# A change to a kernel

A Trainium2 kernel in raw Bass. Each change is traced through the code before it is run; then its result is given, and at the end why.

## The inputs

From the reference program:

~~~python
kernel_name = 'mk_cond_resid_d2_seqx_r4_52c477'
_drawn_inputs = setup_inputs
def setup_inputs(seed: int=0):
    np.random.seed(seed)
    _w = jnp.asarray
    def _rec_inputs():
        import jax
        import jax.numpy as jnp
        _rk = jax.random.key(seed)
        x = -0.000125 + 0.9999 * jax.random.normal(jax.random.fold_in(_rk, 1), (8, 256, 1024), jnp.float32)
        _lenS = 256 - jax.random.randint(jax.random.fold_in(_rk, 7), (8,), 0, max(1, 256 // 4) + 1, jnp.int32)
        _lenS2 = 256 - jax.random.randint(jax.random.fold_in(_rk, 8), (8,), 0, max(1, 256 // 4) + 1, jnp.int32)
        itok_B_0_7 = jax.random.randint(jax.random.fold_in(_rk, 11), (8,), 0, 8, jnp.int32)
        itok_B_0_15 = jax.random.randint(jax.random.fold_in(_rk, 12), (8,), 0, 16, jnp.int32)
        return (x, itok_B_0_7, itok_B_0_15)
    x, itok_B_0_7, itok_B_0_15 = _rec_inputs()
    def _L0_cond_setup():
        import jax, jax.numpy as jnp
        import numpy as np
        TOP_K = 2
        LANG_BIAS = 5.0
        SCALING = 32.0 / 16.0
        LANGUAGE_PAD_ID = -1
        key = jax.random.key(seed)
        ks = jax.random.split(key, 6)
        B, T, D, O, E, R = (4, 512, 1024, 1024, 8, 16)
        x = jax.random.normal(ks[0], (B, T, D), dtype=jnp.float32)
        language_ids = jax.random.randint(ks[1], (B,), 0, E).astype(jnp.int64)
        W = jax.random.normal(ks[2], (O, D), dtype=jnp.float32) * (1.0 / np.sqrt(D))
        Wr = jax.random.normal(ks[3], (E, D), dtype=jnp.float32) * (1.0 / np.sqrt(D))
        A = jax.random.normal(ks[4], (E, R, D), dtype=jnp.float32) * (1.0 / np.sqrt(D))
        Bm = jax.random.normal(ks[5], (O, R), dtype=jnp.float32) * 0.0
        Bm = jnp.broadcast_to(Bm, (E, O, R)) + jax.random.normal(ks[5], (E, O, R), dtype=jnp.float32) * 0.02
        return {'x': x, 'language_ids': language_ids, 'W': W, 'Wr': Wr, 'A': A, 'B': Bm}
    _L0_cond_all = _L0_cond_setup()
    _L0_cond_in = {k: v for k, v in _L0_cond_all.items() if k in ('W', 'Wr', 'A', 'B')}
    del _L0_cond_all
    def _L1_cond_setup():
        import jax, jax.numpy as jnp
        import numpy as np
        MAX_LORAS = 16
        IN, OUT = (1024, 1024)
        B, S = (8, 512)
        key = jax.random.key(seed)
        k1, k2, k3 = jax.random.split(key, 3)
        x = jax.random.normal(k1, (B, S, IN), dtype=jnp.float32)
        adapter_ids = jax.random.randint(k2, (B,), 0, MAX_LORAS)
        weight = jax.random.normal(k3, (MAX_LORAS, OUT, IN), dtype=jnp.float32) * 0.02
        return {'x': x, 'adapter_ids': adapter_ids, 'weight': weight}
    _L1_cond_all = _L1_cond_setup()
    _L1_cond_in = {k: v for k, v in _L1_cond_all.items() if k in ('weight',)}
    del _L1_cond_all
    return {'x': x, 'itok_B_0_7': itok_B_0_7, 'itok_B_0_15': itok_B_0_15, 'L0_cond_W': _L0_cond_in['W'], 'L0_cond_Wr': _L0_cond_in['Wr'], 'L0_cond_A': _L0_cond_in['A'], 'L0_cond_B': _L0_cond_in['B'], 'L1_cond_weight': _L1_cond_in['weight']}
def setup_inputs(seed=0):
    import zlib
    import numpy as np
    out = dict(_drawn_inputs(seed))
    spreads = {}
    factors = {'L0_cond_Wr': 4.977}
    for name, (base, spread) in spreads.items():
        noise = np.random.default_rng([zlib.crc32(name.encode()), seed]).standard_normal(out[name].shape)
        drawn = base * np.exp(spread * noise) if base else spread * noise
        out[name] = jnp.asarray(drawn.astype(out[name].dtype))
    for name, factor in factors.items():
        out[name] = (out[name] * factor).astype(out[name].dtype)
    return out
~~~

## The kernel

This version passes the check below. Parts that the changes do not touch are left out, as marked.

~~~python
import concourse.bass as bass
from concourse import mybir
from contextlib import ExitStack
def cond_resid_kernel(nc, x, lang_ids, adapter_ids, w0, wr, a, b, w1, out):
    F32 = mybir.dt.float32
    F32R = mybir.dt.float32r
    I32 = mybir.dt.int32
    U32 = mybir.dt.uint32
    ALU = mybir.AluOpType
    ACT = mybir.ActivationFunctionType
    NB, T, D = x.shape
    E, R, _ = a.shape
    NA = w1.shape[0]
    P = 128
    Q = 4
    S = P // Q
    DQ = D // Q
    M = D // P
    HM = M // 2
    HALF = 512
    XT = HALF // P
    TT = T // P
    SPANS = NB * T // (2 * HALF)
    ER = E * R
    FC = ER + E
# ... lines 26 to 33 stand in the diff
    QUARTERS = ("11", "22", "21", "12")
    ADDED = ("11", "22", "12")
    def product_end(s, i, r=HM - 1):
        first = 16 * (7 * s + AT[i])
# ... lines 38 to 40 left out
    def x_item(s, h, t):
        return ("x", s, h, t)
    GROUPS = 3
    NW1 = NB * M
    L1_OUTS = NB * 2 * TT
    OUTS = 4
    KEPT = 4
    RAW = 3
# ... lines 49 to 56 stand in the diff
    for n in range(NW1):
        SLOT["w1", n] = (N_LOADS + n) % RAW if n < EARLY else (n - EARLY + RAW) % RAW1
    ALL_LOADS = LOADS + [("w1", n) for n in range(NW1)]
    TURN_AT = {item: k for k, item in enumerate(ALL_LOADS)}
    FILLS, BEFORE = {}, {}
    for s in range(RAW1):
# ... lines 63 to 69 stand in the diff
    for i in (5, 4, 3):
        PIECES += [("bd",)] if i == 4 else []
        PIECES += [("u", i, r) for r in range(HM)] + [("x", 0, i, k) for k in range(HM)]
    for i in ORDER:
        PIECES += [("x", 1, i, k) for k in range(HM)]
    PIECE_AT = {p: k for k, p in enumerate(PIECES)}
# ... lines 76 to 83 left out
    UNIT_AT = {u: n for n, u in enumerate(UNITS)}
    x_rows = x.rearrange("n t d -> (n t) d")
    out_rows = out.rearrange("n t d -> (n t) d")
    a_rows = a.rearrange("e r d -> (e r) d")
    w1_rows = w1.rearrange("n o i -> (n o) i")
    b_pairs = b.rearrange("(c e) (s k) r -> c s e (k r)", c=Q, s=S)
    x1_kept = nc.dram_tensor("x1_kept", [NB, P, M, T], F32, kind="Internal").ap()
    ctx = ExitStack()
    with ctx:
        def sb(name, shape, dt=F32):
            return ctx.enter_context(nc.sbuf_tensor(name, shape, dt))
        def sem(name):
            return ctx.enter_context(nc.semaphore(name))
        OP = HM * HALF
        W_SHAPE, X_SHAPE, RING_SHAPE = [P, 10 * OP], [P, M, D], [P, RING, HALF]
        with nc.sbuf_tensor("weights_f32", W_SHAPE, F32) as weights_f, \
                nc.sbuf_tensor("turned_w_f32", X_SHAPE, F32) as turned_wf, \
                nc.sbuf_tensor("tokens_f32", X_SHAPE, F32) as tokens_f, \
                nc.sbuf_tensor("ring_f32", RING_SHAPE, F32) as ring_f:
# ... lines 103 to 107 left out
        bT_hi, bT_lo = sb("bT_hi", [ER, D], F32R), sb("bT_lo", [ER, D], F32R)
        bd_hi, bd_lo = sb("bd_hi", [ER, HALF], F32R), sb("bd_lo", [ER, HALF], F32R)
        gT_hi, gT_lo = sb("gT_hi", [ER, 2, HALF], F32R), sb("gT_lo", [ER, 2, HALF], F32R)
        fac = sb("fac", [P, M, ER + S])
        raw = sb("raw", [P, RAW, D])
        stage = sb("stage", [P, 2, D])
        ident = sb("ident", [P, P])
# ... lines 115 to 120 left out
        GT = 2 * XT
# ... lines 122 to 130 left out
        banks = ctx.enter_context(nc.psum_tensor("banks", [P, 8, HALF], F32))
# ... lines 132 to 134 left out
        def u_whole(i, low):
            at = op_at(f"{i}{'hl'[low]}")
            return weights[:, at:at + OP].rearrange("p (r f) -> p r f", r=HM)
        def quarter_w(i, r, of=turned_wf):
# ... lines 139 to 143 left out
        early_hi = weights[:, op_at("7h"):op_at("7h") + 2 * OP].rearrange("p (m f) -> p m f", m=M)
        early_lo = weights[:, op_at("6h"):op_at("6h") + 2 * OP].rearrange("p (m f) -> p m f", m=M)
# ... lines 146 to 150 left out
        def quarter_x(h, m, of=tokens_f):
            return of[:, h * XT:(h + 1) * XT, m * P:(m + 1) * P]
        def half_x(h, t, last):
            return tokens_f[:, h * XT + t, last * HALF:(last + 1) * HALF]
# ... lines 155 to 157 left out
        def unit(s, i, k, low, of=ring):
            return of[:, UNIT_AT[s, i, k, low] % RING].rearrange("p (t f) -> p t f", t=XT)
        def x_part(s, i, k, low):
            if s == 0 and i in (1, 2):
                return (early_lo if low else early_hi)[:, (HM if i == 2 else 0) + k].rearrange("p (t f) -> p t f", t=XT)
            if low and i in (7, 5, 4, 3):
                return own_place(i, k, tokens)
            return unit(s, i, k, low)
# ... lines 166 to 181 stand in the diff
                return bd_sum, bd_hi[:], bd_lo[:]
            if kind == "u":
                _, i, r = p
                return s2_sum(r) if i == 6 else quarter_w(i, r), u_part(i, r, 0), u_part(i, r, 1)
            _, s, i, k = p
# ... lines 187 to 190 left out
            src = unit(s, i, k, 1, ring_f) if i == 6 else own_place(i, k, tokens_f)
            return src, x_part(s, i, k, 0), x_part(s, i, k, 1)
        def main_bank(s, r):
            return banks[:, (4 * s + r) % 8, :]
        def side_bank(s, r):
            return banks[:, (4 * s + 4 + r) % 8, :]
        def feature_bank(s, h, t):
            return (0 if s else 4) + 2 * h + t // 2
        def features_of(s, h):
            at = feature_bank(s, h, 0)
            return banks[:, at:at + 2, 0:2 * FC]
        def gT_ps(s):
            at = 0 if s else 4
            return banks[:, at:at + 2, :]
        def kept_slot(e):
            return stage[:].rearrange("p a (b f) -> p (a b) f", b=2)[:, e % KEPT]
        wr_raw = sums2[:, 0, 0:2 * P]
        spare = stage[:].rearrange("p s f -> p (s f)")
        h_all = spare[:, 0:GT * FC].rearrange("p (j f) -> p j f", j=GT)
        def scratch(k):
            at = GT * FC + k * GT * E
# ... lines 212 to 217 stand in the diff
        wr_zeroed = sem("wr_zeroed")
        consts = sem("consts")
        ones_added = sem("ones_added")
        transposed = sem("transposed")
        fac_done = sem("fac_done")
        setup = sem("setup")
        t1_done = sem("t1_done")
        t2_done = sem("t2_done")
# ... lines 226 to 232 left out
        hi_done = sem("hi_done")
        lo_done = sem("lo_done")
        steps = sem("steps")
        featured = sem("featured")
# ... lines 237 to 264 left out
        def featured_at(s, h, t):
            return GT * s + XT * h + t
        def w1_part(g, low):
            if g % GROUPS == 2:
                return turned_w[:, HM * low:HM * (low + 1)].rearrange("p s (m f) -> p (s m) f", m=2)
            at = 4 * OP * (g % GROUPS) + 2 * OP * low
            return weights[:, at:at + 2 * OP].rearrange("p (m f) -> p m f", m=M)
# ... lines 272 to 274 left out
        TURN_SLOT = [n % 2 if n < EARLY_TURNS else (n - EARLY_TURNS + 2) % W1_TURNS for n in range(NW1)]
        TURN_BEFORE = [max((k for k in range(n) if TURN_SLOT[k] == TURN_SLOT[n]), default=None) for n in range(NW1)]
        def w1_turn(n):
            at = 8 * OP + TURN_SLOT[n] * D
            return weights_f[:, at:at + D]
        def x1_place(row, low, of=tokens):
            at = (row % 2) * XT + (0 if low else 2)
            return of[:, at:at + 2]
        def x1_landed(row):
            if row == 0:
                return x1_place(row, 1, tokens_f)
            if row == 1:
                return turned_wf[:, HM:HM + 2]
# ... lines 288 to 290 left out
        def raw_tile(slot):
            return raw[:, slot] if slot < RAW else ring_f[:, 2 * (slot - RAW):2 * (slot - RAW) + 2]\
                .rearrange("p s f -> p (s f)")
        def l1_bank(o):
            return banks[:, (o + 4) % 8, :]
        block = ctx.enter_context(nc.Block())
        @block.sync
        def _(sp):
            def fill(item, rows):
                s = SLOT[item]
# ... lines 301 to 315 stand in the diff
                else:
                    fill(item, w0.rearrange("(q m s) d -> m s q d", m=M, s=S)[item[1]])
            def load_w1(n):
                item = ("w1", n)
                if BEFORE[item]:
                    sp.wait_ge(transposed, TURN_AT[BEFORE[item]] + 1)
# ... lines 322 to 327 stand in the diff
            ids = [sp.value_load(adapters[0:1, r:r + 1], min_val=0, max_val=NA - 1) for r in range(NB)]
            for n in range(NW1):
                load_w1(n)
        @block.gpsimd
        def _(pool):
            nc.gpsimd.memset(wr_raw, 0.0).then_inc(wr_zeroed, 1)
            nc.gpsimd.memset(ident[:], 0.0).then_inc(consts, 1)
            nc.gpsimd.iota(iota_i[:], [[1, E]], base=0, channel_multiplier=0).then_inc(consts, 1)
            pool.wait_ge(consts, 1)
            nc.gpsimd.affine_select(out=ident[:], in_=ident[:], compare_op=ALU.not_equal, fill=1.0, base=0,
                                    pattern=[[-1, P]], channel_multiplier=1).then_inc(consts, 1)
            pool.wait_ge(consts, 3)
            def add_ones(item):
                m = item[1] % M
                spot = raw_tile(SLOT[item]).rearrange("p (q j) -> p q j", q=Q)[:, :, m * S:(m + 1) * S]
# ... lines 343 to 351 stand in the diff
                a21, a22 = quarter_w(5, r), quarter_w(4, r)
                nc.gpsimd.tensor_tensor(a21, a21, a22, ALU.add).then_inc(s1_done, 1)
            for r in range(HM):
                make_s1(r)
            for n in range(NW1):
                add_ones(("w1", n))
        @block.vector
        def _(dve):
            def turn(item):
                src = raw_tile(SLOT[item])
                if item[0] == "w":
                    dve.wait_ge(ones_added, item[1] + 1)
                    dst = turned_wf[:, item[1]]
                else:
                    dve.wait_ge(raw_loaded[SLOT[item]], FILLS[item] * (Q * 16))
                if item[0] == "b":
                    dve.wait_ge(steps, product_end(0, 2))
# ... lines 369 to 384 stand in the diff
                    dve.wait_ge(s1_done, p[2] + 1)
                if p[0] == "u" and p[1] == 7:
                    dve.wait_ge(s2_done, p[2] + 1)
                if p[0] == "x" and p[2] == 3:
                    dve.wait_ge(t3_done, (p[1] + 1) * XT)
                _, high_part, low_part = sides(p)
                nc.vector.tensor_tensor(low_part, sides(p)[0], high_part.bitcast(F32), ALU.subtract).then_inc(lo_done, 1)
            def lows(kind, *which):
                for r in range(HM):
                    low((kind, *which, r))
            def make_t1(s, t):
                dve.wait_ge(transposed, TURN_AT[x_item(s, 1, t)] + 1)
                dve.wait_ge(featured, featured_at(s, 0, t) + 1)
                dve.wait_ge(lo_done, PIECE_AT[("x", 1, 1, HM - 1) if s else ("xt", t)] + 1)
                nc.vector.tensor_tensor(half_x(0, t, 0), half_x(1, t, 0), half_x(0, t, 0), ALU.subtract)\
                    .then_inc(t1_done, 1)
            def make_t2(s, k):
                if s == 0:
                    dve.wait_ge(t1_done, k + 1)
                    dst, b22, t1 = t2_early[:, :, k * P:(k + 1) * P], half_x(1, k, 1), half_x(0, k, 0)
                    b22, t1 = (v.rearrange("p (m f) -> p m f", m=HM) for v in (b22, t1))
                else:
                    dve.wait_ge(t1_done, 2 * XT)
                    dve.wait_ge(steps, k_end(*UNITS[UNIT_AT[1, 6, k, 1] - RING][0:3]))
                    dst, b22, t1 = unit(1, 6, k, 1, ring_f), quarter_x(1, HM + k), quarter_x(0, k)
                nc.vector.tensor_tensor(dst, b22, t1, ALU.subtract).then_inc(t2_done, 1)
            def make_t3(s, t):
                dve.wait_ge(featured, featured_at(s, 1, t) + 1)
                dve.wait_ge(t1_done, s * XT + t + 1)
                nc.vector.tensor_tensor(half_x(1, t, 0), half_x(1, t, 1), half_x(1, t, 0), ALU.subtract)\
                    .then_inc(t3_done, 1)
            def make_t4(s, k):
                dve.wait_ge(t2_done, s * HM + k + 1)
                if s == 0:
                    b21 = half_x(0, k, 1).rearrange("p (m f) -> p m f", m=HM)
# ... lines 420 to 422 left out
                nc.vector.tensor_tensor(b21, b21, t2, ALU.subtract).then_inc(t4_done, 1)
            def sum_bd():
                nc.vector.tensor_tensor(bd_sum, b_turned[:, 0:HALF], b_turned[:, HALF:D], ALU.subtract)\
                    .then_inc(bd_summed, 1)
            def make_s4(r):
                dve.wait_ge(s2_done, r + 1)
                a12 = quarter_w(3, r)
                nc.vector.tensor_tensor(a12, a12, s2_sum(r), ALU.subtract).then_inc(s4_done, 1)
# ... lines 431 to 436 stand in the diff
                dve.wait_ge(s3_done, r + 1)
                nc.vector.tensor_tensor(s2_sum(r), quarter_w(4, r), quarter_w(7, r), ALU.subtract).then_inc(s2_done, 1)
            def make_gates(s):
                at = lambda step: s * GATE_STEPS + step
                dve.wait_ge(h_copied, 2 * s + 2)
                nc.vector.tensor_tensor(
                    logits.rearrange("p (r t) e -> p r t e", t=TT),
                    h_all[:, :, ER:FC].rearrange("p (r t) e -> p r t e", t=TT),
                    bias[:, s * HM:(s + 1) * HM, :].unsqueeze(2).to_broadcast([P, HM, TT, E]),
                    ALU.add).then_inc(gate_steps, 1)
                dve.wait_ge(gate_steps, at(1))
# ... lines 448 to 451 left out
                dve.wait_ge(gate_steps, at(2))
                nc.vector.tensor_tensor(drop[:], top[:, :, 1], largest[:], ALU.subtract).then_inc(drop_ready, 1)
# ... lines 454 to 456 left out
                dve.wait_ge(gate_steps, at(3))
                nc.vector.tensor_copy(pick[:], top_i[:, :, 0:2]).then_inc(gate_steps, 1)
                dve.wait_ge(second_ready, s + 1)
                nc.vector.tensor_scalar(total[:], second[:], 1.0, None, ALU.add).then_inc(gate_steps, 1)
                dve.wait_ge(gate_steps, at(5))
# ... lines 462 to 465 left out
                dve.wait_ge(gate_steps, at(6))
# ... lines 467 to 469 left out
                dve.wait_ge(gate_steps, at(7))
# ... lines 471 to 474 left out
                dve.wait_ge(gate_steps, at(8))
                nc.vector.tensor_tensor(gates, hot1, hot2, ALU.add).then_inc(gate_steps, 1)
                dve.wait_ge(gate_steps, at(9))
                h = h_all[:, :, 0:ER].rearrange("p j (e r) -> p j e r", e=E)
                nc.vector.tensor_tensor(h, h, gates.unsqueeze(3).to_broadcast([P, GT, E, R]), ALU.mult)\
                    .then_inc(gate_steps, 1)
            def gT_low(s):
                dve.wait_ge(gT_hi_done, s + 1)
                nc.vector.tensor_tensor(gT_lo[:], gT_ps(s), gT_hi[:].bitcast(F32), ALU.subtract).then_inc(gT_done, 1)
            def add_p1(s, r):
                dve.wait_ge(steps, product_end(s, 2, r))
                dve.wait_ge(p1_copied, HM * s + r + 1)
                nc.vector.tensor_tensor(sums13[:, r], side_bank(s, r), sums13[:, r], ALU.add).then_inc(p1_added, 1)
            def add_up(s, quarter, r):
# ... lines 489 to 491 left out
                elif quarter == "22":
# ... lines 493 to 499 left out
                nc.vector.tensor_tensor(kept_slot(e), side_bank(s, r), part, ALU.add).then_inc(summed_up, 1)
            def x1_low(row):
                for j in range(2):
                    dve.wait_ge(x1_hi_done, 2 * row + j + 1)
                    nc.vector.tensor_tensor(x1_place(row, 1)[:, j], x1_landed(row)[:, j],
                                            x1_place(row, 0)[:, j].bitcast(F32), ALU.subtract).then_inc(x1_ready, 1)
            def turn_w1(n):
                item = ("w1", n)
                dve.wait_ge(ones_added, M + n + 1)
# ... lines 509 to 512 left out
                nc.vector.transpose(w1_turn(n).rearrange("p (m q s) -> p q m s", m=M, q=Q),
                                    raw_tile(SLOT[item]).rearrange("p (q m j) -> p q m j", q=Q, m=M))\
                    .then_inc(transposed, 1)
            def low_w1(n):
# ... lines 517 to 563 stand in the diff
            make_s3(0)
            make_s2(0)
            turn(("w", 5))
            low(("x", 0, 6, 3))
# ... lines 568 to 570 left out
            turn(("w", 6))
# ... lines 572 to 574 left out
            turn(("w", 7))
# ... lines 576 to 578 left out
            for t in range(XT):
# ... lines 580 to 590 left out
            turn(("b",))
# ... lines 592 to 595 left out
            def span(s):
# ... lines 597 to 611 left out
                else:
                    sum_bd()
                    for t in range(XT):
# ... lines 615 to 628 left out
                if s == 0:
                    for t in range(XT):
                        turn(x_item(1, 0, t))
# ... lines 632 to 641 left out
            turn(x_item(1, 1, 0))
            for r in range(HM):
                add_up(0, "12", r)
            for t in range(1, XT):
                turn(x_item(1, 1, t))
            low(("x", 1, 1, 2))
            low(("x", 1, 1, 3))
            for t in range(XT):
                make_t1(1, t)
            make_gates(1)
            for t in range(XT):
# ... lines 653 to 672 left out
            for n in range(10, NW1):
                turn_w1(n)
                low_w1(n - 1)
                if n > M + 2 and n % M == 2:
                    x1_low(n // M)
            low_w1(NW1 - 1)
        @block.scalar
        def _(act):
            act.wait_ge(wr_zeroed, 1)
            for c in range(Q):
                act.dma_start(wr_raw[c * S:c * S + E, :], wr[:, c * DQ:(c + 1) * DQ]).then_inc(wr_loaded, 16)
            act.dma_start(lang_i[:], lang_ids.partition_broadcast(P)).then_inc(lang_loaded, 16)
            act.dma_start(adapters[:], adapter_ids.unsqueeze(0)).then_inc(adapters_loaded, 16)
# ... lines 686 to 692 stand in the diff
                    act.wait_ge(transposed, TURN_AT["b",] + 1)
                elif kind == "bd":
                    act.wait_ge(bd_summed, 1)
                elif kind == "u":
                    _, i, r = p
                    if i == 6:
                        act.wait_ge(s2_done, r + 1)
                        act.wait_ge(steps, product_end(0, 1))
                    elif i == 7:
                        act.wait_ge(s3_done, r + 1)
                        act.wait_ge(steps, product_end(0, 1))
                    elif i == 5:
                        act.wait_ge(s1_done, r + 1)
                        act.wait_ge(steps, product_end(0, 2))
                    elif i == 4:
                        act.wait_ge(transposed, TURN_AT["w", HM + r] + 1)
                        act.wait_ge(t4_done, XT)
                    else:
                        act.wait_ge(s4_done, r + 1)
                        act.wait_ge(lo_done, PIECE_AT["bd",] + 1)
                else:
                    _, s, i, k = p
                    if i == 6:
                        act.wait_ge(t2_done, HM * s + k + 1)
                    elif i == 7:
                        act.wait_ge(t3_done, (s + 1) * XT)
                    elif i == 5:
                        act.wait_ge(t1_done, (s + 1) * XT)
                    elif i == 4:
                        act.wait_ge(t4_done, s * HM + (HM if s == 0 else k + 1))
                    else:
                        act.wait_ge(transposed, TURN_AT[x_item(s, 1 if i == 3 else 0, XT - 1)] + 1)
                    if UNIT_AT[s, i, k, 0] >= RING:
                        last = UNITS[UNIT_AT[s, i, k, 0] - RING]
                        act.wait_ge(steps, k_end(*last[0:3]))
                    if i in (1, 2):
                        last = UNITS[UNIT_AT[s, i, k, 1] - RING]
                        act.wait_ge(steps, k_end(*last[0:3]))
                nc.scalar.activation(sides(p)[1], sides(p)[0], ACT.Copy).then_inc(hi_done, 1)
            def highs(kind, *which):
                for r in range(HM):
                    high((kind, *which, r))
            def copy_h(s, h):
                act.wait_ge(featured, featured_at(s, h, XT - 1) + 1)
# ... lines 737 to 739 left out
                nc.scalar.activation(h_all[:, h * XT:(h + 1) * XT, :].rearrange("p (k i) f -> p k (i f)", i=2),
                                     features_of(s, h), ACT.Copy).then_inc(h_copied, 1)
# ... lines 742 to 744 left out
            def gT_high(s):
# ... lines 746 to 748 left out
                nc.scalar.activation(gT_hi[:], gT_ps(s), ACT.Copy).then_inc(gT_hi_done, 1)
            def copy_p1(s, r):
                act.wait_ge(steps, product_end(s, 1, r))
                if s:
                    act.wait_ge(summed_up, added_at(0, "22", r) + 1)
                nc.scalar.activation(sums13[:, r], main_bank(s, r), ACT.Copy).then_inc(p1_copied, 1)
            def copy_u2(s, r):
# ... lines 756 to 758 left out
                else:
                    act.wait_ge(s4_done, r + 1)
                    act.wait_ge(lo_done, PIECE_AT["u", 6, r] + 1)
                nc.scalar.activation(sums2[:, r], main_bank(s, r), ACT.Copy).then_inc(u2_copied, 1)
            def copy_u3(s, r):
                act.wait_ge(steps, product_end(s, 7, r))
                act.wait_ge(summed_up, added_at(s, "11", r) + 1)
                nc.scalar.activation(sums13[:, r], main_bank(s, r), ACT.Copy).then_inc(u3_copied, 1)
# ... lines 767 to 779 left out
            def copy_c21(s, r):
# ... lines 781 to 783 left out
                nc.scalar.activation(kept_slot(e), main_bank(s, r), ACT.Copy).then_inc(c21_copied, 1)
            def load_x1(row):
                if row < 2:
                    act.wait_ge(steps, product_end(1, 4))
                elif row == 3:
                    act.wait_ge(summed_up, added_at(1, "12", HM - 1) + 1)
                elif row >= 4:
# ... lines 791 to 795 left out
            def x1_high(row):
# ... lines 797 to 799 left out
                elif row >= 2:
                    act.wait_ge(l1_ready, (row - 1) * 2 * TT)
                for j in range(2):
                    nc.scalar.activation(x1_place(row, 0)[:, j], x1_landed(row)[:, j],
                                         ACT.Copy).then_inc(x1_hi_done, 1)
            def high_w1(n):
                g = n // HM
                act.wait_ge(transposed, TURN_AT["w1", n] + 1)
# ... lines 808 to 811 left out
                nc.scalar.activation(w1_dest(n, 0), w1_turn(n).rearrange("p (m f) -> p m f", m=M), ACT.Copy)\
                    .then_inc(w1_hi_done, 1)
            def put_out(o):
# ... lines 815 to 821 left out
                nc.scalar.activation(sums13[:, s].rearrange("p (q k s) -> p q k s", q=Q, k=HM),
                                     l1_bank(o).rearrange("p (k q s) -> p q k s", q=Q, k=HM),
                                     ACT.Copy).then_inc(l1_copied, 1)
                act.wait_ge(l1_copied, o + 1)
# ... lines 826 to 846 stand in the diff
            highs("x", 0, 7)
            exponentials(0)
            for r in range(HM):
                copy_u2(0, r)
            high(("b",))
            gT_high(0)
            def span(s):
# ... lines 854 to 862 left out
                else:
                    high(("bd",))
# ... lines 865 to 889 left out
            for r in range(HM):
                copy_p1(1, r)
# ... lines 892 to 902 left out
            for o in range(L1_OUTS):
                for n in range(M + 2 + 2 * o, M + 2 + 2 * o + 2):
# ... lines 905 to 910 left out
                elif last == 0 and row + 3 < NB:
                    load_x1(row + 3)
                elif last == 2 * TT - 1 and row + 2 < NB:
                    x1_high(row + 2)
            for s in range(OUTS):
                act.wait_ge(stored[s], L1_OUTS // OUTS * 16)
        @block.tensor
        def _(pe):
# ... lines 919 to 936 stand in the diff
                x_hi, x_lo = x_part(s, i, k, 0), x_part(s, i, k, 1)
                nc.tensor.matmul(ps, u_hi, x_hi, start=first and k == 0, stop=False, skip_group_check=True)
                nc.tensor.matmul(ps, u_hi, x_lo, start=False, stop=False, skip_group_check=True)
                nc.tensor.matmul(ps, u_lo, x_hi, start=False, stop=k == HM - 1, skip_group_check=True)\
                    .then_inc(steps, 1)
            def lora(s, quarter, r):
                m = r + (HM if quarter[0] == "2" else 0)
                half = 1 if quarter[1] == "2" else 0
                ps = main_bank(s, r) if quarter == "21" else side_bank(s, r)
                c = slice(m * P, (m + 1) * P)
                b_hi, b_lo = (bd_hi[:, c], bd_lo[:, c]) if quarter == "12" else (bT_hi[:, c], bT_lo[:, c])
                nc.tensor.matmul(ps, b_hi, gT_hi[:, half, :], start=quarter == "11", stop=False, skip_group_check=True)
                nc.tensor.matmul(ps, b_hi, gT_lo[:, half, :], start=False, stop=False, skip_group_check=True)
                nc.tensor.matmul(ps, b_lo, gT_hi[:, half, :], start=False, stop=True,
                                 skip_group_check=True).then_inc(lora_done, 1)
            def turn_gated(s):
                pe.wait_ge(gate_steps, (s + 1) * GATE_STEPS)
                pe.wait_ge(p1_added, HM * s + 2)
                for j in range(GT):
                    turn_g = nc.tensor.transpose(gT_ps(s)[:, j // XT, (j % XT) * P:(j % XT + 1) * P],
                                                 h_all[:, j, 0:ER], ident[:])
                turn_g.then_inc(gT_turned, 1)
            def whole_piece(s, i, k):
                pe.wait_ge(lo_done, PIECE_AT["x", s, i, HM - 1 if (s, i) == (0, 6) else k] + 1)
                if s == 0 and k == 0:
                    pe.wait_ge(lo_done, PIECE_AT["u", i, HM - 1] + 1)
            def first_products():
                for r in range(HM):
# ... lines 965 to 970 stand in the diff
                    for k in range(HM):
                        step(0, 2, k, r, side_bank(0, r), True)
            def product(s, i, wait_bank, first, bank, ks=range(HM)):
# ... lines 974 to 979 left out
            def span(s):
# ... lines 981 to 985 left out
                pe.wait_ge(lo_done, PIECE_AT["b",] + 1)
# ... lines 987 to 993 left out
                for r in range(HM):
                    lora(s, "21", r)
                product(s, 3, lambda r: pe.wait_ge(summed_up, added_at(s, "22", r) + 1), False, side_bank)
# ... lines 997 to 1005 stand in the diff
            features(1, 1)
            product(1, 1, lambda r: pe.wait_ge(summed_up, added_at(0, "12", r) + 1), True, main_bank)
            product(1, 2, lambda r: pe.wait_ge(h_copied, 3 + r // 2), True, side_bank)
            span(1)
            for row in range(NB):
                pe.wait_ge(x1_ready, 2 * (row + 1))
                for j in range(2):
                    g = 2 * row + j
                    pe.wait_ge(w1_ready, (g + 1) * HM)
                    for t in range(TT):
# ... lines 1016 to 1018 left out
                        elif o < 2 * HM:
# ... lines 1020 to 1023 left out
                        for m in range(M):
# ... lines 1025 to 1028 left out
                            mm = nc.tensor.matmul(l1_bank(o), x_lo, w_hi, start=False, stop=m == M - 1)
                        mm.then_inc(l1_ready, 1)
_INS = ['x', 'itok_B_0_7', 'itok_B_0_15', 'L0_cond_W', 'L0_cond_Wr', 'L0_cond_A', 'L0_cond_B', 'L1_cond_weight']
_OUTS = [((8, 256, 1024), 'float32')]
def kernel(**inputs):
# ... lines 1034 to 1039 left out
    for name in _INS:
        a = _np.ascontiguousarray(inputs[name])
        arrays[f"in_{name}_dram"] = a
        args.append(nc.dram_tensor(f"in_{name}_dram", a.shape, _mybir.dt.from_np(a.dtype), kind="ExternalInput").ap())
    for i, (shape, dtype) in enumerate(_OUTS):
        dt = _mybir.dt.from_np(_np.dtype(dtype))
        args.append(nc.dram_tensor(f"out_{i}_dram", shape, dt, kind="ExternalOutput").ap())
# ... lines 1047 to 1050 left out
~~~

## The check

Each version is built for the chip and then run in the instruction-level simulator with its race detector on. The run must end, and the outputs must be finite and agree with the reference within bounds. A version can fail by a data race, a semaphore race, a deadlock, NaN or inf, wrong values, a read of memory that it has not written, or a refusal by the build. The simulator fills memory that was never written with NaN and refuses most reads of bytes that still belong to an earlier tile. The race detector takes semaphore waits and drains, with what follows from them, as order. Queue order serves between TensorE's matmuls and transposes, except in the row-tile case below; on another engine it does not order a compute instruction's write after an earlier compute instruction's read, whatever the distance. It also counts as data races, when nothing orders them, two engines on one PSUM bank and 32-partition quadrant, reads included; two matmuls from different row tiles of one tiling mode into one bank and quadrant; and two Pool instructions in which different Q7 cores both read or both write the same 16 partitions, the cores being counted from each operand's start partition. A wait on an engine's compute instruction covers its earlier compute instructions. Most reads of SBUF or PSUM bytes last written under another tensor's name are refused, padding included.

## Change 1, to the kernel above

~~~diff
--- before.py
+++ after.py
@@ -26,8 +26,7 @@
     LANG_BIAS = 5.0
     SCALING = 2.0
     GATE_STEPS = 10
-    WARM = 44
-    FILL = 12
+    WARM = 12
     assert ER == P and M == 8 and T == 2 * P and SPANS == 2 and HALF == HM * P
     ORDER = (1, 2, 6, 7, 5, 4, 3)
     AT = {i: j for j, i in enumerate(ORDER)}
@@ -49,8 +48,10 @@
     RAW1 = 5
     EARLY = 9
     EARLY_TURNS = 8
-    LOADS = ([("a",)] + [x_item(0, 0, t) for t in range(XT)] + [("w", m) for m in range(HM)] +
-             [x_item(0, 1, t) for t in range(XT)] + [("w", m) for m in range(HM, M)] + [("b",)] +
+    FRONT = [("a",)] + [x_item(0, 0, t) for t in range(XT)] + [("w", 0)]
+    FRONT_AT = {item: k for k, item in enumerate(FRONT)}
+    FRONT_BANK = (0, 2, 6, 0, 2, 6)
+    LOADS = ([("w", m) for m in range(1, HM)] + [x_item(0, 1, t) for t in range(XT)] + [("w", m) for m in range(HM, M)] + [("b",)] +
              [x_item(1, h, t) for h in range(2) for t in range(XT)])
     N_LOADS = len(LOADS)
     SLOT = {item: k % RAW for k, item in enumerate(LOADS)}
@@ -63,7 +64,7 @@
         here = [item for item in ALL_LOADS if SLOT[item] == s]
         for k, item in enumerate(here):
             FILLS[item] = k + 1
-            BEFORE[item] = here[k - 1] if k else None
+            BEFORE[item] = here[k - 1] if k else FRONT[s] if s < RAW else None
     PIECES = [("xt", t) for t in range(XT)] + [("wt", r) for r in range(HM)]
     PIECES += [("x", 0, 6, t) for t in range(XT)] + [("u", 6, r) for r in range(HM)]
     PIECES += [("u", 7, r) for r in range(HM)] + [("x", 0, 7, k) for k in range(HM)] + [("b",)]
@@ -166,16 +167,22 @@
         assert [UNIT_AT[0, 6, k, low] for k in range(HM) for low in range(2)] == list(range(RING))
         def t2_by_tile(t, low):
             return ring[:, low::2, t * P:(t + 1) * P]
+        def front_ps(item):
+            at = FRONT_BANK[FRONT_AT[item]]
+            return banks[:, at:at + 2, :]
+        def front_tiles(item):
+            return front_ps(item).rearrange("p b (m f) -> p (b m) f", f=P)
         def sides(p):
             kind = p[0]
             if kind == "xt":
                 t = p[1]
                 cut = slice(t * P, (t + 1) * P)
-                return (tokens_f[:, t].rearrange("p (m f) -> p m f", m=M), early_hi[:, :, cut], early_lo[:, :, cut])
+                return front_tiles(x_item(0, 0, t)), early_hi[:, :, cut], early_lo[:, :, cut]
             if kind == "wt":
                 r = p[1]
                 pairs = weights[:, 0:4 * OP].rearrange("p (i l r f) -> p i l r f", i=2, l=2, r=HM)
-                return (turned_wf[:, r].rearrange("p (i f) -> p i f", i=2), pairs[:, :, 0, r], pairs[:, :, 1, r])
+                turned = turned_wf[:, r].rearrange("p (i f) -> p i f", i=2) if r else front_ps(("w", 0))
+                return turned, pairs[:, :, 0, r], pairs[:, :, 1, r]
             if kind == "b":
                 return b_turned, bT_hi[:], bT_lo[:]
             if kind == "bd":
@@ -212,6 +219,10 @@
             return spare[:, at:at + GT * E].rearrange("p (j e) -> p j e", j=GT)
         logits, top, hot1, hot2, gates = (scratch(k) for k in range(5))
         raw_loaded = [sem(f"raw_loaded{s}") for s in range(RAW1)]
+        front_loaded = [sem(f"front_loaded{k}") for k in range(len(FRONT))]
+        front_turned = sem("front_turned")
+        front_copied_act = sem("front_copied_act")
+        front_copied_dve = sem("front_copied_dve")
         wr_loaded = sem("wr_loaded")
         lang_loaded = sem("lang_loaded")
         adapters_loaded = sem("adapters_loaded")
@@ -301,15 +312,24 @@
                 for c in range(Q):
                     sp.dma_start(raw_tile(s)[c * S:(c + 1) * S, :].rearrange("p (q j) -> p q j", q=Q),
                                  rows[:, :, c * DQ:(c + 1) * DQ]).then_inc(raw_loaded[s], 16)
+            def load_front(k):
+                item = FRONT[k]
+                if item[0] == "a":
+                    rows = a_rows[:, :]
+                elif item[0] == "x":
+                    rows = x_rows[item[3] * P:(item[3] + 1) * P, :]
+                else:
+                    rows = w0.rearrange("(q m s) d -> m q s d", m=M, s=S)[0]
+                sp.dma_start(raw_tile(k), rows).then_inc(front_loaded[k], 16)
             def load(item):
-                if BEFORE[item]:
+                if BEFORE[item] in FRONT_AT:
+                    sp.wait_ge(front_turned, FRONT_AT[BEFORE[item]] + 1)
+                elif BEFORE[item]:
                     sp.wait_ge(transposed, TURN_AT[BEFORE[item]] + 1)
                 if item[0] == "b":
                     for c in range(Q):
                         sp.dma_start(raw_tile(SLOT[item])[c * S:(c + 1) * S, :].rearrange("p (e f) -> p e f", e=E // Q),
                                      b_pairs[c]).then_inc(raw_loaded[SLOT[item]], 16)
-                elif item[0] == "a":
-                    fill(item, a_rows[:, :].rearrange("(q s) d -> s q d", s=S))
                 elif item[0] == "x":
                     t0 = item[1] * 2 * HALF + item[2] * HALF + item[3] * P
                     fill(item, x_rows[t0:t0 + P, :].rearrange("(q s) d -> s q d", s=S))
@@ -322,6 +342,8 @@
                 else:
                     sp.wait_ge(steps, product_end(1, 3))
                 fill(item, w1_rows[bass.ds(ids[n // M] * D, D), :].rearrange("(q m s) d -> m s q d", m=M, s=S)[n % M])
+            for k in range(len(FRONT)):
+                load_front(k)
             for item in LOADS:
                 load(item)
             sp.wait_ge(adapters_loaded, 16)
@@ -343,9 +365,27 @@
                 pool.wait_ge(raw_loaded[SLOT[item]], FILLS[item] * (Q * 16))
                 nc.gpsimd.tensor_tensor(spot, spot, ident[:].rearrange("p (q j) -> p q j", q=Q), ALU.add)\
                     .then_inc(ones_added, 1)
-            for m in range(HM):
+            def make_t1(t):
+                pool.wait_ge(transposed, TURN_AT[x_item(0, 1, t)] + 1)
+                pool.wait_ge(featured, featured_at(0, 0, t) + 1)
+                if t == 0:
+                    pool.wait_ge(lo_done, PIECE_AT["wt", HM - 1] + 1)
+                else:
+                    pool.wait_ge(t2_done, t)
+                nc.gpsimd.tensor_tensor(half_x(0, t, 0), half_x(1, t, 0), half_x(0, t, 0), ALU.subtract)\
+                    .then_inc(t1_done, 1)
+            pool.wait_ge(front_loaded[FRONT_AT["w", 0]], 16)
+            spot = raw_tile(FRONT_AT["w", 0]).rearrange("p (q m j) -> p m q j", q=Q, m=M)[:, 0]
+            nc.gpsimd.tensor_tensor(spot, spot, ident[:].rearrange("p (q j) -> p q j", q=Q), ALU.add)\
+                .then_inc(ones_added, 1)
+            for m in range(1, HM):
                 add_ones(("w", m))
-            for r in range(HM):
+            make_t1(0)
+            make_t1(1)
+            make_t1(2)
+            add_ones(("w", HM))
+            make_t1(3)
+            for r in range(1, HM):
                 add_ones(("w", HM + r))
             def make_s1(r):
                 pool.wait_ge(gate_steps, GATE_STEPS)
@@ -369,16 +409,12 @@
                     nc.vector.transpose(b_turned.rearrange("p (m q k) -> p k q m", m=M, q=Q),
                                         src.rearrange("p (e k r) -> p k e r", e=E // Q, r=R)).then_inc(transposed, 1)
                     return
-                if item[0] == "a":
-                    nc.vector.transpose(fac[:, :, 0:ER].rearrange("p m (q s) -> p q m s", q=Q),
-                                        src.rearrange("p (q m j) -> p q m j", q=Q, m=M)).then_inc(transposed, 1)
-                    return
                 if item[0] == "x":
                     if item[1] == 1:
                         dve.wait_ge(steps, product_end(0, 3 if item[2] else 4))
                     dst = tokens_f[:, item[2] * XT + item[3]]
                 nc.vector.transpose(dst.rearrange("p (m q s) -> p q m s", m=M, q=Q),
-                                    src.rearrange("p (q m j) -> p q m j", q=Q, m=M)).then_inc(transposed, 1)
+                                    src.rearrange("p (q j m) -> p q m j", q=Q, m=M)).then_inc(transposed, 1)
             def low(p):
                 dve.wait_ge(hi_done, PIECE_AT[p] + 1)
                 if p[0] == "u" and p[1] == 4:
@@ -431,6 +467,8 @@
             def make_s3(r):
                 dve.wait_ge(transposed, TURN_AT["w", HM + r] + 1)
                 dve.wait_ge(lo_done, PIECE_AT["wt", r] + 1)
+                if r == 0:
+                    dve.wait_ge(front_copied_act, 4)
                 a11, a21 = quarter_w(7, r), quarter_w(5, r)
                 nc.vector.tensor_tensor(a11, a11, a21, ALU.subtract).then_inc(s3_done, 1)
             def make_s2(r):
@@ -517,47 +555,43 @@
                 dve.wait_ge(w1_hi_done, n + 1)
                 nc.vector.tensor_tensor(w1_dest(n, 1), w1_turn(n).rearrange("p (m f) -> p m f", m=M),
                                         w1_dest(n, 0).bitcast(F32), ALU.subtract).then_inc(w1_ready, 1)
-            turn(("a",))
-            turn(x_item(0, 0, 0))
+            def copy_front(t):
+                dve.wait_ge(front_turned, FRONT_AT[x_item(0, 0, t)] + 1)
+                nc.vector.tensor_copy(tokens_f[:, t].rearrange("p (b f) -> p b f", b=2), front_ps(x_item(0, 0, t)))\
+                    .then_inc(front_copied_dve, 1)
             dve.wait_ge(wr_loaded, Q * 16)
-            nc.vector.transpose(fac[:, :, ER:ER + S], wr_raw.rearrange("p (m j) -> p m j", m=M)).then_inc(fac_done, 1)
-            turn(x_item(0, 0, 1))
-            low(("xt", 0))
+            nc.vector.transpose(fac[:, :, ER:ER + S], wr_raw.rearrange("p (j m) -> p m j", m=M)).then_inc(fac_done, 1)
             dve.wait_ge(consts, 3)
             nc.vector.tensor_copy(iota_f[:], iota_i[:]).then_inc(setup, 1)
             dve.wait_ge(lang_loaded, 16)
             nc.vector.tensor_copy(lang_f[:], lang_i[:]).then_inc(setup, 1)
-            turn(x_item(0, 0, 2))
             dve.wait_ge(setup, 2)
             nc.vector.tensor_tensor(bias[:], iota_f[:].unsqueeze(1).to_broadcast([P, NB, E]),
                                     lang_f[:].unsqueeze(2).to_broadcast([P, NB, E]), ALU.is_equal).then_inc(setup, 1)
-            low(("xt", 1))
             dve.wait_ge(setup, 3)
             nc.vector.tensor_scalar(bias[:], bias[:], LANG_BIAS, None, ALU.mult).then_inc(setup, 1)
-            turn(x_item(0, 0, 3))
+            copy_front(0)
+            low(("xt", 0))
+            low(("xt", 1))
+            copy_front(2)
             low(("xt", 2))
-            turn(("w", 0))
             low(("xt", 3))
+            low(("wt", 0))
             turn(("w", 1))
-            low(("wt", 0))
             turn(("w", 2))
             low(("wt", 1))
             turn(("w", 3))
             low(("wt", 2))
             turn(x_item(0, 1, 0))
             low(("wt", 3))
-            make_t1(0, 0)
             turn(x_item(0, 1, 1))
             make_t2(0, 0)
-            make_t1(0, 1)
             turn(x_item(0, 1, 2))
             low(("x", 0, 6, 0))
             make_t2(0, 1)
-            make_t1(0, 2)
             turn(x_item(0, 1, 3))
             low(("x", 0, 6, 1))
             make_t2(0, 2)
-            make_t1(0, 3)
             turn(("w", 4))
             low(("x", 0, 6, 2))
             make_t2(0, 3)
@@ -686,7 +720,9 @@
             def high(p):
                 kind = p[0]
                 if kind == "xt":
-                    act.wait_ge(transposed, TURN_AT[x_item(0, 0, p[1])] + 1)
+                    act.wait_ge(front_turned, FRONT_AT[x_item(0, 0, p[1])] + 1)
+                elif kind == "wt" and p[1] == 0:
+                    act.wait_ge(front_turned, FRONT_AT["w", 0] + 1)
                 elif kind == "wt":
                     act.wait_ge(transposed, TURN_AT["w", p[1]] + 1)
                 elif kind == "b":
@@ -826,21 +862,31 @@
                 dst = out_rows[row * T + t * P:row * T + (t + 1) * P, :]\
                     .rearrange("p (q h f) -> h p q f", q=Q, h=2)[half]
                 act.dma_start(dst, sums13[:, s].rearrange("p (q f) -> p q f", q=Q)).then_inc(stored[s], 16)
-            for t in range(XT):
-                high(("xt", t))
+            def copy_front(item):
+                act.wait_ge(front_turned, FRONT_AT[item] + 1)
+                if item[0] == "a":
+                    dst, src = fac[:, :, 0:ER], front_tiles(item)
+                else:
+                    dst = (tokens_f[:, item[3]] if item[0] == "x" else turned_wf[:, 0])
+                    dst, src = dst.rearrange("p (b f) -> p b f", b=2), front_ps(item)
+                nc.scalar.activation(dst, src, ACT.Copy).then_inc(front_copied_act, 1)
+            copy_front(("a",))
+            high(("xt", 0))
+            high(("xt", 1))
+            copy_front(x_item(0, 0, 1))
+            high(("xt", 2))
+            high(("xt", 3))
+            copy_front(x_item(0, 0, 3))
             high(("wt", 0))
+            copy_front(("w", 0))
             high(("wt", 1))
             high(("wt", 2))
             copy_h(0, 0)
             high(("wt", 3))
-            copy_p1(0, 0)
-            copy_p1(0, 1)
-            high(("x", 0, 6, 0))
-            high(("x", 0, 6, 1))
-            copy_p1(0, 2)
-            high(("x", 0, 6, 2))
-            copy_p1(0, 3)
-            high(("x", 0, 6, 3))
+            for r in range(HM):
+                copy_p1(0, r)
+            for t in range(XT):
+                high(("x", 0, 6, t))
             copy_h(0, 1)
             highs("u", 6)
             highs("u", 7)
@@ -919,18 +965,42 @@
             pe.wait_ge(consts, 3)
             for _ in range(WARM):
                 nc.tensor.matmul(banks[:, 0, 0:P], ident[:], ident[:], start=True, stop=True)
-            def features(s, h):
+            def turn_front(item):
+                k = FRONT_AT[item]
+                if item[0] == "w":
+                    pe.wait_ge(ones_added, 1)
+                    pe.wait_ge(lo_done, PIECE_AT["xt", 1] + 1)
+                    pe.wait_ge(front_copied_act, 2)
+                else:
+                    pe.wait_ge(front_loaded[k], 16)
+                if item == x_item(0, 0, 2):
+                    pe.wait_ge(front_copied_act, 1)
+                elif item == x_item(0, 0, 3):
+                    pe.wait_ge(front_copied_dve, 1)
+                    pe.wait_ge(lo_done, PIECE_AT["xt", 0] + 1)
+                rows = raw_tile(k).rearrange("p (k m) -> p m k", m=M)
+                for m in range(M):
+                    turn = nc.tensor.transpose(front_tiles(item)[:, m], rows[:, m], ident[:])
+                turn.then_inc(front_turned, 1)
+            def feature(s, h, t):
                 if s == 0 and h == 0:
-                    pe.wait_ge(fac_done, 1)
-                for t in range(XT):
+                    if t == 0:
+                        pe.wait_ge(fac_done, 1)
+                    if t % 2 == 0:
+                        pe.wait_ge(front_copied_dve, t // 2 + 1)
+                    pe.wait_ge(front_copied_act, (1, 2, 2, 3)[t])
+                else:
                     if s and t % 2 == 0:
                         pe.wait_ge(c21_copied, 2 * h + t // 2 + 1)
                     pe.wait_ge(transposed, TURN_AT[x_item(s, h, t)] + 1)
-                    xT = tokens_f[:, h * XT + t].rearrange("p (m f) -> p m f", m=M)
-                    ps = banks[:, feature_bank(s, h, t), (t % 2) * FC:(t % 2 + 1) * FC]
-                    for m in range(M):
-                        mm = nc.tensor.matmul(ps, xT[:, m, :], fac[:, m, 0:FC], start=m == 0, stop=m == M - 1)
-                    mm.then_inc(featured, 1)
+                xT = tokens_f[:, h * XT + t].rearrange("p (m f) -> p m f", m=M)
+                ps = banks[:, feature_bank(s, h, t), (t % 2) * FC:(t % 2 + 1) * FC]
+                for m in range(M):
+                    mm = nc.tensor.matmul(ps, xT[:, m, :], fac[:, m, 0:FC], start=m == 0, stop=m == M - 1)
+                mm.then_inc(featured, 1)
+            def features(s, h):
+                for t in range(XT):
+                    feature(s, h, t)
             def step(s, i, k, r, bank, first):
                 ps = bank.rearrange("p (t f) -> p t f", t=XT)
                 u_hi, u_lo = (u_part(i, r, low)[:, k * P:(k + 1) * P] for low in range(2))
@@ -965,6 +1035,7 @@
                     pe.wait_ge(lo_done, PIECE_AT["wt", r] + 1)
                     for k in range(HM):
                         step(0, 1, k, r, main_bank(0, r), True)
+                pe.wait_ge(front_copied_act, 4)
                 features(0, 1)
                 for r in range(HM):
                     pe.wait_ge(h_copied, 1 + r // 2)
@@ -997,9 +1068,16 @@
                 pe.wait_ge(lo_done, PIECE_AT["bd",] + 1)
                 for r in range(HM):
                     lora(s, "12", r)
-            features(0, 0)
-            for _ in range(FILL):
-                nc.tensor.matmul(banks[:, 0, 0:P], ident[:], ident[:], start=True, stop=True)
+            turn_front(("a",))
+            turn_front(x_item(0, 0, 0))
+            turn_front(x_item(0, 0, 1))
+            feature(0, 0, 0)
+            turn_front(x_item(0, 0, 2))
+            turn_front(x_item(0, 0, 3))
+            feature(0, 0, 1)
+            turn_front(("w", 0))
+            feature(0, 0, 2)
+            feature(0, 0, 3)
             first_products()
             span(0)
             features(1, 0)
~~~

### Trace

1. Hunks in order.
 - Constants: `WARM` 44 to 12, `FILL` gone.
 - `FRONT` (a, four x tiles, w0) leaves `LOADS`. `FRONT_BANK` (0,2,6,0,2,6) gives PSUM bank pairs.
 - `BEFORE` of the first fills becomes `FRONT[s]` for s < RAW.
 - `sides` of xt and wt 0 read PSUM.
 - New semaphores: `front_loaded[0..5]`, `front_turned`, `front_copied_act`, `front_copied_dve`.
 - SP: `load_front`, and `load` waits on `front_turned`.
 - Pool: gets a separate ones-add for w0 and takes `make_t1` for span 0.
 - DVE: the turn layout becomes `(q j m)`; `make_s3(0)` waits `front_copied_act` 4; startup reordered, with `copy_front`.
 - ACT: `high` waits and startup order.
 - PE: `turn_front`, `feature`, and a wait before `features(0, 1)`.

2. Raw slots. `load_front(k)` writes `raw_tile(k)`, k = 0..5. `RAW` is 3, so `raw_tile` gives raw[0..2] for k < 3 and ring_f[:, 2*(k-3):...] for k = 3,4,5, which is ring units 0..5. `SLOT` is k % 3 for `LOADS`. The first fills go to raw 0,1,2: w1, w2, w3. `BEFORE` gives FRONT[0..2] = a, x0, x1, with waits front_turned 1, 2, 3. That counts PE transposes in FRONT order, and the PE order is a, x0, x1, x2, x3, w0, so the counts match.

3. Ring slots 3..5. Is the ring free when reused? Ring units are first written by x/6 highs and lows, and so on. RING is 2*HM = 8 by the assert. `front_loaded` tiles x2 (k=3), x3 (k=4) and w0 (k=5) sit in units 0..5 until PE transposes them. First ring writers: `high(("x",0,6,t))` writes `t2_by_tile(t, 0)` presumably, after t2_done t+1. t2_done follows t1_done, which follows featured t+1 on PE. For t = 0, `feature(0,0,0)` is issued before `turn_front(x2)`. But Pool `make_t1(0)` waits lo_done of wt HM-1, which follows low(wt 0), which follows ACT high(wt 0) waiting front_turned 6. So all front transposes are complete, and ring writes are ordered by ACT's own chain. Closed. The ring is read under the name ring_f or ring; the opening `with` blocks alias by address.

4. "Most reads of SBUF or PSUM bytes last written under another tensor's name are refused." Slots 3..5 are written through ring_f and read through ring_f. w1 later does the same. Closed.

5. PSUM hazards. WARM writes bank 0 and TensorE order serves. a uses banks 0-1, x0 2-3, x1 6-7, x2 0-1, x3 2-3, w0 6-7. Features (0,0) use feature_bank = 4 + t//2, so banks 4, 5.
 - x2 over a: waits front_copied_act 1, ACT's copy of a. Closed.
 - x3 over x0: readers are ACT high xt 0, DVE copy_front(0) and low xt 0. Waits are front_copied_dve 1 and lo_done xt 0; the low waits hi_done 1. Closed.
 - w0 over x1: readers are high xt1, low xt1, and ACT copy x1 (front_copied_act 2). All three are waited.
 ACT and DVE may read the same bank at once: for x0, ACT high(xt 0) reads banks 2-3 on front_turned 2 while DVE `copy_front(0)` waits only front_turned 2. That is reads against reads on one bank and quadrant.

6. Does anything order those two? DVE: `copy_front(t)` does `dve.wait_ge(front_turned, FRONT_AT[x_item(0, 0, t)] + 1)` and then `tensor_copy` from `front_ps(x_item(0,0,0))`, banks 2-3. ACT: `copy_front(("a",))`, then `high(("xt", 0))` with `act.wait_ge(front_turned, 2)`, source `front_tiles(x_item(0,0,0))`, banks 2-3. DVE's earlier waits are wr_loaded, consts, lang_loaded and setup; none involves hi_done. ACT's earlier waits are front_turned 1. No wait on front_copied_dve exists in the printed ACT lines. PE's only one is before x3 and features. So ACT's read and DVE's read of banks 2-3, all partitions, are unordered. The Trainium skill's PSUM page says a ScalarE read with a VectorE read in one bank × quadrant raises the collision, reads included.

7. Could the detector see them as ordered otherwise? The paths into ACT's high xt 0 go back to PE turn x0, the a copy and `wr_zeroed` only. The paths into DVE's copy go back to PE turn x0, DMA and Pool. PE's transposes of x0 do not follow any DVE copy. Unordered in both directions. The same holds for x1: ACT `copy_front(x_item(0,0,1))` comes after high(xt 1), and DVE low(xt 1) waits hi_done 2 only, so it may overlap ACT's copy of banks 6-7. For x2, DVE `copy_front(2)` faces high(xt 2) on banks 0-1. For x3, ACT's copy faces low(xt 3). For w0, ACT's copy faces low(wt 0).

8. Timing as a filter: is overlap merely possible? For x1, low(xt 1) starts once hi_done reaches 2, just as ACT begins copying the same banks. A detector that uses waits as order needs no actual overlap.

9. Other places, briefly.
 - Layout: `(q j m)` takes column q*256 + j*8 + m as feature of chunk m; over blocks q the partition is q*32 + j, so the in-chunk partition p has column p*8+m. `turn_front` uses `(k m) -> m k` with k = 128, column k*8+m, which is consistent. `fac` wr uses `(j m)` within each quarter, partition c*32 + j: also column c*256 + j*8 + m. Layout agrees.
 - Weights: w rows in `load_front` use `(q m s)` with m = 0, partition q*32+s. Turned tiles have P columns in order q*32+s, like the DVE turn. The ones for w0 go to `(q m j)` m=0, columns q*256 + j, at partition q*32+j: output rows q*256+s, matching columns. Agrees.
 - Turned-w readers: `make_s3(0)` waits front_copied_act 4, but the copies of a, x1, x3, w0 make exactly 4. Closed.
 - t1 on Pool has SBUF operands only.

10. Deadlock check. PE x2 waits the ACT a copy, which needs front_turned 1. PE x3 needs low xt 0, which needs ACT high xt 0, needing front_turned 2. PE feature 1 needs front_copied_act 2, after high xt 1. w0 needs low xt 1. `feature(0,0,2)` needs DVE copy 2. `feature` 3 needs front_copied_act 3, after high xt 3. ACT's following high(wt 0) needs front_turned 6, which precedes feature 2 on PE. No cycle.

11. Weighing. The unordered ACT and DVE reads of PSUM banks 2-3 arise at the start, on every schedule as an absent order, and again in the pairs of step 7. Layouts, ring slots and counts close. The forecast is a PSUM bank conflict, reported as a data race.

Verdict before the run: it fails with a data race (chance of passing: 6 in 100).

### Result

The version failed with a data race.

~~~text
PsumBankConflict: PSUM bank conflict (core 0): DVE READ(banks) and the earlier Activation READ(banks) both use PSUM bank 2, partitions 0-31, and nothing orders them: the earlier instruction is Activation instruction #8 and engine DVE is only synchronized with Activation instructions through #0.
Prior Instruction I-2677 : ACT Activation wait:S[front_turned]>=2 out=[dt.float32r@weights_set+12288:[[20480, 128], [512, 8], [1, 128]]] in=[dt.float32@banks_set+1024:[[4096, 128], [1, 1024]], 0, 1, 0] func=ActivationFunctionType.Copy  update:S[hi_done]++1
Current Instruction I-1782 : DVE TensorCopy wait:S[front_turned]>=2 out=[dt.float32@tokens_f32_set:[[8192, 128], [1, 1024]]] in=[dt.float32@banks_set+1024:[[4096, 128], [1, 1024]]]  update:S[front_copied_dve]++1
~~~

## Trying a fix

Step 6 found it: DVE's TensorCopy in `copy_front(0)` and Activation #8, `high(("xt", 0))`, both read PSUM bank 2 after `front_turned` 2. Step 7 lists the sibling pairs for x1, x2, x3 and w0. Each DVE read must wait for the last ACT read of its tile.

~~~diff
--- before.py
+++ after.py
@@ -558,4 +558,5 @@
             def copy_front(t):
                 dve.wait_ge(front_turned, FRONT_AT[x_item(0, 0, t)] + 1)
+                dve.wait_ge(hi_done, PIECE_AT["xt", t] + 1)
                 nc.vector.tensor_copy(tokens_f[:, t].rearrange("p (b f) -> p b f", b=2), front_ps(x_item(0, 0, t)))\
                     .then_inc(front_copied_dve, 1)
@@ -573,8 +574,11 @@
             copy_front(0)
             low(("xt", 0))
+            dve.wait_ge(front_copied_act, 2)
             low(("xt", 1))
             copy_front(2)
             low(("xt", 2))
+            dve.wait_ge(front_copied_act, 3)
             low(("xt", 3))
+            dve.wait_ge(front_copied_act, 4)
             low(("wt", 0))
             turn(("w", 1))
~~~

For x0 and x2, DVE now follows `hi_done` 1 and 3; for x1, x3 and w0 it follows `front_copied_act` 2, 3 and 4, the last ACT reads of those tiles. ACT needs only PE turns there, and the PE turns need earlier lows and copies, so no cycle appears. Bank reuse stays covered by the existing PE waits. The risk left is a second fault in the moved startup or in left-out lines; the printed orders and layouts show none. Chance of passing: 83 in 100.

The patched version passed the check.

The check named one pair, and with the added waits it finds no unordered pair; the patched version was not run on a chip. The patch cures the fault and keeps the change's direct PSUM sources. It gives up the overlap of DVE's reads with ACT's on each tile. "Each DVE read must wait" is too strong: a wait the other way would also serve, for instance ACT's copy of x1 after `low(("xt", 1))`. No hunk was tested alone.

## Why change 1 failed

The rule is in the check's text and in the Trainium skill's PSUM page: two engines on one bank and quadrant conflict unless something orders them, reads against reads included. A shared wait on the PE transpose orders each reader after the producer, and neither reader after the other.

Before the change `sides` read `tokens_f` and `turned_wf` in SBUF, where reads by ACT and DVE need no order between them.

A chip would likely be affected too: the PSUM page measured ScalarE reads overlapping VectorE reads raising `PSUM_COLLISION`, with wrong data in the readers. Both engines are released by one semaphore value, so overlap is likely (not run).

The trace in hindsight. Steps 6 and 7 decided it. The run's message confirms the pair of step 6. The printed code supports the pairs for x1, x2, x3 and w0; none was reported by name, and the patched version orders them all.

Step 9 is false in "over blocks q the partition is q*32 + j": in `turn`, q indexes the row block, and the feature quarter is the partition group c of `fill`, giving partition c*32+j and feature c*256+j*8+m. Its conclusion stands, and the passing run settles the layout doubt.

Step 6's list of ACT's earlier waits omits `wr_zeroed`, without effect. Step 3 rested on left-out lines of `sides`.

To carry over. When a change makes PSUM tiles the source for several consumers, list every engine that reads each bank. Check that a wait, or a chain of waits, in either direction orders each pair of reads by two engines that share a bank and a 32-partition quadrant; a shared wait on the producer does not.
